# A change to a kernel

A Trainium2 kernel in raw Bass. Each change is traced through the code before it is run; then its result is given, and at the end why.

## The inputs

From the reference program:

~~~python
kernel_name = 'mk_gnn_preln_d2_gnn_r8_844b83'
~~~

The reference program's inputs, by name, type and shape:

~~~text
x: float32 [6250, 512]
src: int32 [100000]
dst: int32 [100000]
edge_attr_8: float32 [100000, 8]
L0_gnn_W: float32 [512, 512]
L0_gnn_b: float32 [512]
L0_gnn_w_att_src: float32 [8, 64]
L0_gnn_w_att_dst: float32 [8, 64]
L1_gnn_W_self: float32 [512, 512]
L1_gnn_W_neigh: float32 [512, 512]
L1_gnn_bias: float32 [512]
L1_gnn_gamma: float32 [512]
L1_gnn_beta: float32 [512]
~~~

## The kernel

This version passes the check below. Parts that the changes do not touch are left out, as marked.

~~~python
import concourse.bass as bass
from concourse import mybir
from contextlib import ExitStack
F32 = mybir.dt.float32
F32R = mybir.dt.float32r
BF16 = mybir.dt.bfloat16
I32 = mybir.dt.int32
ALU = mybir.AluOpType
ACT = mybir.ActivationFunctionType
AX = mybir.AxisListType
N_NODES, N_EDGES, DIM, HEADS = 6250, 100000, 512, 8
HEAD_DIM = DIM // HEADS
P = 128
KC = DIM // P
NT = -(-N_NODES // P)
LAST_ROWS = N_NODES - (NT - 1) * P
CHUNKS = P // HEADS
TILES = -(-N_EDGES // (P * CHUNKS)) * CHUNKS
TPC = TILES // CHUNKS
CHUNK = TPC * P
PAIRS = TILES // 2
LAST_PAIR = (N_EDGES - 1) // (2 * P)
ROWS = TILES // 8
ROW_EDGES = 8 * P
FULL_ROWS = N_EDGES // ROW_EDGES
REST = N_EDGES - FULL_ROWS * ROW_EDGES
FULL_TILES = N_EDGES // P
BUCKETS = NT + 1
PAD_DST = 8000
BIG = 1e38
EPS = 1e-5
SLOPE = 0.2
RING = 8
WEIGHED, WORK = 5, 3
AHEAD = 2
GW = 2 * DIM
EW = HEADS + 1
COUNT_STEPS, PLACE_STEPS = 8, 17
CODE = 512
def wait(eng, sem, value):
    if not (isinstance(value, int) and value <= 0):
        eng.wait_ge(sem, value)
def ring(buf, u, depth, width):
    return buf[:, bass.ds((u % depth) * width, width)]
def gnn_kernel(nc, x, src, dst, dist, w0t, b0, att_src, att_dst, wst, wnt, bias, gamma, beta, out):
    h_tab = nc.dram_tensor("h_tab", (NT * P, DIM), F32).ap()
    es_tab = nc.dram_tensor("es_tab", (NT * P, HEADS), F32).ap()
    x1_tab = nc.dram_tensor("x1_tab", (NT * P, DIM), F32).ap()
    h1_tab = nc.dram_tensor("h1_tab", (NT * P, DIM), F32).ap()
    dst_tab = nc.dram_tensor("dst_tab", (TILES * P, 1), I32).ap()
    src_tab = nc.dram_tensor("src_tab", (TILES * P, 1), I32).ap()
    dist_tab = nc.dram_tensor("dist_tab", (TILES * P, HEADS), F32).ap()
    ctx = ExitStack()
    with ctx:
        def sb(name, shape, dt=F32):
            return ctx.enter_context(nc.sbuf_tensor(name, shape, dt))
        def sem(name):
            return ctx.enter_context(nc.semaphore(name))
# ... lines 59 to 68 left out
        row_b0 = sb("row_b0", [P, DIM])
        row_as = sb("row_as", [P, DIM])
        row_ad = sb("row_ad", [P, DIM])
        src_e = sb("src_e", [P, TILES + 2 * (RING + 1)], I32)
        src_g = sb("src_g", [P, TILES], I32)
        dst_e = sb("dst_e", [P, TILES])
        same = sb("same", [P, CHUNK + 1], BF16)
        ex_buf = sb("ex_buf", [P, TILES * EW])
        coef = sb("coef", [P, (TILES + 2) * HEADS])
        scan = sb("scan", [P, CHUNK])
        idx_ring = sb("idx_ring", [P, RING * 2], I32)
        xt = [sb(f"xt{k}", [P, DIM]) for k in range(2)]
        hn = [sb(f"hn{k}", [P, DIM]) for k in range(2)]
        hT = [sb(f"hT{k}", [P, DIM]) for k in range(2)]
        ho = [sb(f"ho{k}", [P, DIM]) for k in range(2)]
# ... lines 84 to 108 left out
        st_i = [sb(f"st_i{k}", [P, CHUNKS], I32) for k in range(2)]
# ... lines 110 to 113 left out
        one = sb("one", [1, P])
# ... lines 115 to 120 left out
        with nc.sbuf_tensor("edf", [P, 2 * CHUNK], F32) as edf:
            pass
        with nc.sbuf_tensor("msg", [P, WEIGHED * GW], F32) as msg:
# ... lines 124 to 126 left out
        mT = [sb(f"mT{k}", [P, DIM]) for k in range(2)]
        yo = [sb(f"yo{k}", [P, DIM]) for k in range(2)]
        g_ring = sb("g_ring", [P, RING * GW])
        ps = [ctx.enter_context(nc.psum_tensor(f"bank{b}", [P, 512], F32)) for b in range(8)]
        below = hn[0][0:64, 0:PAIRS]
        src_c = ex_buf[0:ROWS, 0:ROW_EDGES].bitcast(I32)
        dst_c = ex_buf[0:ROWS, ROW_EDGES:2 * ROW_EDGES].bitcast(I32)
        src_cf = ex_buf[0:ROWS, 2 * ROW_EDGES:3 * ROW_EDGES]
        dst_cf = ex_buf[0:ROWS, 3 * ROW_EDGES:4 * ROW_EDGES]
        dst_next = ex_buf[0:ROWS, 4 * ROW_EDGES:5 * ROW_EDGES].bitcast(I32)
        dist_c = edf[0:ROWS, 0:ROW_EDGES * HEADS]
        dst_s = scan[:, :].bitcast(I32)
# ... lines 139 to 145 stand in the diff
        w0 = g_ring[:, late:late + KC * DIM]
        ms, md = ([g_ring[:, late + (KC + 2 * q + k) * DIM:late + (KC + 2 * q + k + 1) * DIM] for k in range(2)]
                  for q in range(2))
        row_bias, row_gamma, row_beta = (scan[:, (2 * KC + q) * DIM:(2 * KC + q + 1) * DIM] for q in range(3))
        ones_r = cont[:, :]
        ex3 = ex_buf[:, :].rearrange("p (t h) -> p t h", h=EW)
        s_w = sem("s_w"); s_row = sem("s_row"); s_ec = sem("s_ec"); s_dist = sem("s_dist"); s_ds = sem("s_ds"); s_w1 = sem("s_w1")
        padded = sem("padded"); p_go = sem("p_go"); v_go = sem("v_go")
        k_id = sem("k_id"); k_cst = sem("k_cst"); k_cf = sem("k_cf")
        e_f = sem("e_f"); e_tr = sem("e_tr"); e_ev = sem("e_ev"); e_same = sem("e_same"); e_sg = sem("e_sg")
        b_mm = sem("b_mm"); b_cnt = sem("b_cnt"); b_tr = sem("b_tr"); b_row = sem("b_row"); b_code = sem("b_code")
        x_in = [sem(f"x_in{k}") for k in range(2)]
        h_out = [sem(f"h_out{k}") for k in range(2)]
        es_out = [sem(f"es_out{k}") for k in range(2)]
        a_st = sem("a_st"); a_mv = sem("a_mv"); a_sd = sem("a_sd"); a_rs = sem("a_rs"); a_nm = sem("a_nm")
        a_h0 = sem("a_h0"); a_tr = sem("a_tr"); a_hT = sem("a_hT"); a_mm = sem("a_mm"); a_hb = sem("a_hb")
        a_h = sem("a_h"); a_ms = sem("a_ms"); a_md = sem("a_md"); a_es = sem("a_es"); a_ed = sem("a_ed")
        d_split = sem("d_split")
        st_in = [sem(f"st_in{k}") for k in range(2)]
        eg_in = [sem(f"eg_in{k}") for k in range(2)]
        es_mv = [sem(f"es_mv{k}") for k in range(2)]
# ... lines 167 to 173 stand in the diff
        done_f0 = sem("done_f0"); done_a0 = sem("done_a0"); done_b0 = sem("done_b0")
        xl = [sem(f"xl{k}") for k in range(2)]
        x1_out = [sem(f"x1_out{k}") for k in range(2)]
        h1_out = [sem(f"h1_out{k}") for k in range(2)]
        f_r9 = sem("f_r9"); f_rr = sem("f_rr"); f_w = sem("f_w"); f_x1 = sem("f_x1"); f_st = sem("f_st")
        f_mv = sem("f_mv"); f_sd = sem("f_sd"); f_rs = sem("f_rs"); f_nm = sem("f_nm"); f_h1 = sem("f_h1")
        numbers = sem("numbers")
        in1 = sem("in1"); idx1 = sem("idx1"); hi1 = sem("hi1"); lo1 = sem("lo1")
# ... lines 182 to 197 left out
        def part_of_coef(first, n):
            return coef[:, first:first + n]
# ... lines 200 to 211 left out
        block = ctx.enter_context(nc.Block())
        def disorder(eng):
            eng.wait_ge(o_flag, 1)
            c = eng.value_load(flag[0:1, 0:1], min_val=0, max_val=N_EDGES)
            return eng.snap(c)
        def sort_tiles(eng, body):
            body(0, P)
            with eng.Fori(1, FULL_TILES) as t:
                body(t, P)
            body(FULL_TILES, N_EDGES - FULL_TILES * P)
        def bounds(eng, d):
            c = eng.value_load(code[0:1, bass.ds(d, 1)], min_val=0, max_val=LAST_PAIR * CODE + LAST_PAIR)
            lo = nc.s_assert_within(c // CODE, 0, LAST_PAIR, skip_runtime_bounds_check_because="a count of pairs")
            hi = nc.s_assert_within(c % CODE, 0, LAST_PAIR, skip_runtime_bounds_check_because="a count of pairs")
            return eng.snap(lo), eng.snap(hi)
        def rest_of(eng, lo, hi, body):
            with eng.If(lo < hi):
                with eng.Fori(lo + 1, hi + 1) as u:
                    body(u)
                eng.nop()
            eng.nop()
        def second_then_rest(eng, lo, hi, second, between, body, after=None, end=None, last=None):
            second_pair = nc.s_assert_within(lo + 1, 1, LAST_PAIR, skip_runtime_bounds_check_because="lo < hi")
            def if_second(step):
                with eng.If(lo < hi):
                    step()
                    eng.nop()
                eng.nop()
# ... lines 240 to 243 left out
            with eng.If(lo + 1 < hi):
                with eng.Fori(lo + 2, hi + 1) as u:
                    body(u)
                eng.nop()
            eng.nop()
            if end:
                end()
            if last:
                if_second(lambda: last(hi))
        def node_tiles(eng, body, peeled=2):
            for d in range(peeled):
                body(d, d % 2)
            with eng.Fori(peeled // 2, NT // 2 - 1) as j:
# ... lines 257 to 260 left out
        def tiles_by_two(eng, body):
            body(0, 0, 0)
            body(1, 1, 0)
            with eng.Fori(1, NT // 2) as j:
                body(2 * j, 0, j)
                body(2 * j + 1, 1, j)
            body(NT - 1, 0, NT // 2)
        def from_tile(d, first):
            return not isinstance(d, int) or d >= first
        def in_tiles(d):
            return not isinstance(d, int) or 0 <= d < NT
        def tile_done(eng, d, lo, done_f, done_b):
            eng.wait_ge(done_f, d)
            eng.wait_ge(done_b, lo + WORK)
# ... lines 275 to 280 stand in the diff
                n, rest = FULL_ROWS * ROW_EDGES * width, REST * width - skip
                sp.dma_start(part[0:FULL_ROWS, :],
# ... lines 283 to 307 stand in the diff
                sp.wait_ge(c_v[0], COUNT_STEPS * t + 1)
                sp.dma_start(dst_col[0:n, :], column(dst, t, n)).then_inc(c_in[0], 16)
            def feed_place(t, n):
                for q in range(3):
                    wait(sp, c_o[q], 16 * t)
                sp.wait_ge(c_v[1], PLACE_STEPS * t + 1)
                sp.dma_start(dst_col[0:n, :], column(dst, t, n)).then_inc(c_in[1], 16)
                sp.dma_start(src_col[0:n, :], column(src, t, n)).then_inc(c_src, 16)
                sp.dma_start(dist_col[0:n, :], dist[bass.ds(t * P, n), :]).then_inc(c_dist, 16)
            fallen = disorder(sp)
            with sp.If(fallen > 0):
# ... lines 319 to 325 left out
                edge_rows(dst_c, dst_sorted, 1, s_ec)
# ... lines 327 to 336 left out
            def load(i, k, n=P):
                sp.wait_ge(a_h0, i - 1)
                sp.dma_start(xt[k][0:n, :], x[bass.ds(i * P, n), :]).then_inc(x_in[k], 16)
# ... lines 340 to 349 left out
            def hand(j, k):
                sp.dma_start(st_i[k][:, :], src_g[:, bass.ds(j * CHUNKS, CHUNKS)]).then_inc(st_in[k], 16)
            def move(j, k, n):
                sp.wait_ge(eg_in[k], 16 * CHUNKS * (n + 1))
                sp.dma_start(es_all[:, bass.ds(j * P, P)], es_r[k][:, :]).then_inc(es_mv[k], 16)
            hand(0, 0)
            hand(1, 1)
            sp.wait_ge(e_ev, 20)
            with sp.Fori(0, TPC // 2 - 1) as j:
# ... lines 359 to 362 left out
            move(TPC - 3, 0, TPC // 2 - 1)
            hand(TPC - 1, 0)
            move(TPC - 2, 1, TPC // 2 - 1)
            move(TPC - 1, 0, TPC // 2)
            with sp.Fori(0, PAIRS // RING) as i:
                for k in range(RING):
                    sp.wait_ge(g_in[k], 32 * (i + 1))
                    sp.sem_inc(in0, 1)
            sp.sem_inc(in0, AHEAD - 1)
            sp.dma_start(ws.rearrange("p (k n) -> p k n", k=KC),
                         wst.rearrange("(k p) n -> p k n", p=P)).then_inc(s_w1, 16)
# ... lines 374 to 389 stand in the diff
            pool.iota(first_i[:, :], pattern=[[P, NT + 1]], base=0, channel_multiplier=0).then_inc(k_cst, 1)
            pool.iota(thr_i[:, :], pattern=[[0, 1]], base=0, channel_multiplier=P).then_inc(k_cst, 1)
            pool.wait_ge(k_id, 2)
            pool.affine_select(out=ident[:, :], in_=ident[:, :], compare_op=ALU.not_equal, fill=1.0, base=0,
                               pattern=[[-1, P]], channel_multiplier=1).then_inc(k_id, 1)
            pool.affine_select(out=pick_last[:, :], in_=pick_last[:, :], compare_op=ALU.not_equal, fill=1.0,
                               base=1 - P, pattern=[[0, 64]], channel_multiplier=1).then_inc(k_id, 1)
            def place(t, n):
# ... lines 398 to 407 left out
            pool.wait_ge(s_row, 48)
            def products(i, k, n):
                pool.wait_ge(a_h, i + 1)
                wait(pool, a_es, i - 1)
                pool.tensor_tensor(ms[k][:, :], ho[k][:, :], row_as[:, :], ALU.mult).then_inc(a_ms, 1)
                wait(pool, a_ed, i - 1)
                pool.tensor_tensor(md[k][:, :], ho[k][:, :], row_ad[:, :], ALU.mult).then_inc(a_md, 1)
# ... lines 415 to 417 left out
            def group(k, n):
                pool.wait_ge(st_in[k], 16 * (n + 1))
                wait(pool, es_mv[k], 16 * n)
                pool.sem_inc(p_go, 1)
                for c in range(CHUNKS):
# ... lines 423 to 427 left out
            with pool.Fori(1, TPC // 2) as j:
                group(0, j)
                group(1, j)
            group(0, TPC // 2)
            def gathers(table, landed, idx_ready, used):
                def pair(i, m):
# ... lines 434 to 437 left out
                    for t in range(2):
                        pool.indirect_dma_start(
                            g_ring[:, k * GW + t * DIM:k * GW + (t + 1) * DIM], None, table,
# ... lines 441 to 453 left out
        @block.scalar
        def _(act):
            def normalise(i, k, n):
                act.wait_ge(a_mv, i + 1)
                act.activation(sd[k][:, :], mv[k][:, 1:2], ACT.Sqrt, bias=eps_c[:, :]).then_inc(a_sd, 1)
                act.wait_ge(a_nm, i + 1)
                wait(act, a_tr, i - 1)
                act.activation(hn[k][:, :], xt[k][:, :], ACT.Relu, bias=nm[k][:, :],
                               scale=rs[k][:, :]).then_inc(a_h0, 1)
# ... lines 463 to 468 stand in the diff
                s = d + u
                act.wait_ge(d_tr, s + 2)
                act.wait_ge(d_mm, s + 1)
                act.copy(ohT_b[:, :], ps[2][:, 0:P].bitcast(BF16)).then_inc(d_cp, 1)
            def tile_d(d, k):
                lo, hi = bounds(act, d)
                step_d(d, lo)
                rest_of(act, lo, hi, lambda u: step_d(d, u))
            act.wait_ge(b_code, 1)
            node_tiles(act, tile_d)
            act.wait_ge(e_same, 3)
            for g in range(0, TPC, 4):
# ... lines 481 to 494 stand in the diff
            def normalise0(d, k):
                act.wait_ge(f_rr, d + 1)
                wait(act, x1_out[k], 8 * (d - k))
                act.copy(rdeg[:, bass.ds(d, 1)], rr[k][:, HEADS:EW])
                for h in range(HEADS):
                    cols = slice(h * HEAD_DIM, (h + 1) * HEAD_DIM)
                    last = act.activation(hn[k][:, cols], ps[k][:, cols], ACT.Copy, scale=rr[k][:, h:h + 1])
                last.then_inc(f_w, 1)
# ... lines 503 to 513 left out
            def tile0(d, k):
# ... lines 515 to 519 left out
                if from_tile(d, 2):
                    sqrt0(d - 2, k)
                    n = LAST_ROWS if isinstance(d, int) and d == NT - 1 else P
                    act.dma_start(xt[k][0:n, :], x[bass.ds(d * P, n), :]).then_inc(xl[k], 16)
# ... lines 524 to 542 left out
            def load_x1(d, k):
                act.dma_start(xt[k][:, :], x1_tab[bass.ds(d * P, P), :]).then_inc(x1l[k], 16)
# ... lines 545 to 551 left out
            def transposed1(d, k):
                act.wait_ge(m_htr, d + 1)
                wait(act, m_self, d - 1)
                act.copy(hT[k][:, :], ps[4][:, :]).then_inc(m_hT, 1)
                act.wait_ge(m_mtr, d + 1)
                wait(act, m_y, d - 1)
                act.copy(mT[k][:, :], ps[5][:, :]).then_inc(m_mT, 1)
# ... lines 559 to 575 left out
            def load_x1(d, k):
                act.dma_start(xt[k][:, :], x1_tab[bass.ds(d * P, P), :]).then_inc(x1l[k], 16)
            def between1(d, k, lo):
                if in_tiles(d - 4):
                    normalise1(d - 4, k)
                if in_tiles(d - 2):
                    transposed1(d - 2, k)
                    if in_tiles(d):
                        load_h1(d, k)
                if in_tiles(d - 5):
                    store1(d - 5, 1 - k)
                if in_tiles(d - 3):
                    load_x1(d - 3, 1 - k)
                    sqrt1(d - 3, 1 - k)
                if in_tiles(d - 1):
# ... lines 591 to 605 left out
            act.wait_ge(s_w1, 80)
        @block.tensor
        def _(pe):
# ... lines 609 to 611 left out
            mm(ps[4][0:1, 0:1], falls[0:ROWS, :], ones_c[0:ROWS, :], start=True, stop=True).then_inc(o_pe, 1)
# ... lines 613 to 628 left out
            pe.nop()
            pe.wait_ge(e_f, 2)
            n = 0
            for part in (dst_cf, src_cf):
                for q in range(2):
                    wait(pe, e_ev, n - 1)
                    for b in range(4):
                        t = part[:, (4 * q + b) * P:(4 * q + b + 1) * P]
                        last = pe.transpose(ps[4 + n % 2][:, b * ROWS:(b + 1) * ROWS], t, ident[0:ROWS, 0:ROWS])
# ... lines 638 to 655 stand in the diff
                for q in range(2):
                    wait(pe, e_ev, n - 1)
                    for h in range(4):
                        t = dist_c[:, b * P * HEADS + 4 * q + h:(b + 1) * P * HEADS:HEADS]
                        last = pe.transpose(ps[4 + n % 2][:, h * ROWS:(h + 1) * ROWS], t, ident[0:ROWS, 0:ROWS])
                    last.then_inc(e_tr, 1)
                    n += 1
            pe.wait_ge(e_ev, 4)
# ... lines 664 to 669 left out
            def step_d(d, u):
# ... lines 671 to 673 left out
                for i in range(2):
                    last = pe.transpose(ps[2][:, i * P // 2:(i + 1) * P // 2].bitcast(BF16),
                                        oh_b[:, i * P:(i + 1) * P], ident_b[:, :])
                last.then_inc(d_tr, 1)
                pe.wait_ge(d_cp, s + 2)
                pe.wait_ge(d_red, s + 1)
                for i in range(2):
                    last = mm(ps[3][:, i * 3 * HEADS:(i + 1) * 3 * HEADS], ohT_b[:, i * P:(i + 1) * P],
                              ed3[:, bass.ds(d * 3 * HEADS, 3 * HEADS)], start=True, stop=True)
                last.then_inc(d_mm, 1)
            def tile_d(d, k):
                lo, hi = bounds(pe, d)
                step_d(d, lo)
                rest_of(pe, lo, hi, lambda u: step_d(d, u))
# ... lines 688 to 710 stand in the diff
                    last = pe.transpose(ps[g // 4 % 2][:, (j - g) * P:(j - g + 1) * P], scan[:, j * P:(j + 1) * P],
                                        ident[:, :])
# ... lines 713 to 719 stand in the diff
                return mm(ps[2 + k][:, 0:EW], one_hot[:, :], ex_buf[:, bass.ds((2 * u + t) * EW, EW)],
                          start=start, stop=True, skip_group_check=True)
            def first0(d, u, k):
                pe.wait_ge(msg0, u + 1)
                pe.wait_ge(hot_f0, d + 1)
                add0(k, oh_first[0], u, 0, True)
                add0(k, oh_first[1], u, 1, False).then_inc(done_f0, 1)
            def step0(u, k):
# ... lines 728 to 741 left out
            pe.wait_ge(s_w1, 80)
            def add1(k, one_hot, u, t, start):
                for part in (hi_r, lo_r):
                    last = mm(ps[k][:, :], one_hot[:, :], part[:, bass.ds((u % WORK) * GW + t * DIM, DIM)],
                              start=start and part is hi_r, stop=True, skip_group_check=True)
                return last
# ... lines 748 to 758 left out
            def transpose1(d, k):
                pe.wait_ge(hl[k], 8 * (d - k) + 16)
                wait(pe, m_hT, d)
                for c in range(KC):
                    last = pe.transpose(ps[4][:, c * P:(c + 1) * P], ho[k][:, c * P:(c + 1) * P], ident[:, :])
                last.then_inc(m_htr, 1)
                pe.wait_ge(m_mn, d + 1)
                wait(pe, m_mT, d)
                for c in range(KC):
                    last = pe.transpose(ps[5][:, c * P:(c + 1) * P], hn[k][:, c * P:(c + 1) * P], ident[:, :])
                last.then_inc(m_mtr, 1)
            def own1(d, k):
# ... lines 771 to 773 left out
                for c in range(KC):
                    last = mm(ps[6 + k][:, :], hT[k][:, c * P:(c + 1) * P], ws[:, c * DIM:(c + 1) * DIM],
                              start=False, stop=False)
                last.then_inc(m_self, 1)
            def neighbours1(d, k):
                pe.wait_ge(m_mT, d + 1)
                for c in range(KC):
                    last = mm(ps[6 + k][:, :], mT[k][:, c * P:(c + 1) * P], wn[:, c * DIM:(c + 1) * DIM],
                              start=False, stop=(c == KC - 1))
                last.then_inc(m_y, 1)
            def tile1(d, k):
# ... lines 785 to 787 left out
                if in_tiles(d - 2):
                    own1(d - 2, k)
                def between():
                    if in_tiles(d - 2):
                        neighbours1(d - 2, k)
                    if in_tiles(d - 1):
                        transpose1(d - 1, 1 - k)
                second_then_rest(pe, lo, hi, lambda u: step1(u, k), between, lambda u: step1(u, k))
            node_tiles(pe, tile1, 4)
            own1(NT - 2, 1)
            neighbours1(NT - 2, 1)
            transpose1(NT - 1, 0)
            own1(NT - 1, 0)
            neighbours1(NT - 1, 0)
        @block.vector
# ... lines 803 to 810 stand in the diff
            copy(iota_f[:, :], iota_i[:, :])
            copy(first_f[:, :], first_i[:, :])
            copy(thr_f[:, :], thr_i[:, :])
            dve.wait_ge(k_id, 4)
            copy(ident_b[:, :], ident[:, :]).then_inc(k_cf, 1)
            dve.memset(ones_c[:, :], 1.0)
            dve.wait_ge(o_in, 64)
            tt(src_cf, dst_c, dst_next, ALU.is_gt).then_inc(o_v, 1)
            dve.wait_ge(o_v, 1)
            dve.tensor_reduce(falls[0:ROWS, :], src_cf, AX.X, ALU.add).then_inc(o_v, 1)
            dve.wait_ge(o_pe, 1)
            copy(flag[:, :], ps[4][0:1, 0:1]).then_inc(o_flag, 1)
            def one_hots(q, t, n, per_tile):
# ... lines 824 to 835 left out
                step(copy(dst_f, dst_col))
                step(ts(above[:, 0:BUCKETS], first_f[:, :], dst_f, None, ALU.is_le, ALU.add, accum_out=n_above))
                step(tt(hi_hot, above[:, 0:BUCKETS], above[:, 1:], ALU.subtract))
                step(ts(n_above, n_above, -float(P), float(P), ALU.mult, ALU.add))
                step(tt(lo_f, n_above, dst_f, ALU.add))
                step(ts(lo_hot, iota_f[:, :], lo_f, None, ALU.is_equal))
                return step
            def count(t, n):
                step = one_hots(0, t, n, COUNT_STEPS)
                dve.wait_ge(c_pe[0], t + 1)
                step(tt(table, table, ps[0][:, 0:BUCKETS], ALU.add))
            def look_up(t, n):
                step = one_hots(1, t, n, PLACE_STEPS)
                step(ts(diag, ident[:, :], dst_f, None, ALU.mult))
                dve.wait_ge(c_pe[1], 2 * t + 1)
                step(copy(lo_hotT, ps[1][:, 0:P]))
                dve.wait_ge(c_pe[1], 2 * t + 2)
                step(tt(picked, hi_hot, ps[2][:, 0:BUCKETS], ALU.mult))
                step(dve.tensor_reduce(base_f, picked, AX.X, ALU.add))
                step(ts(same_dst, ps[3][:, 0:P], dst_f, None, ALU.is_equal))
                step(tt(same_dst, same_dst, lower, ALU.mult))
                step(dve.tensor_reduce(rank_f, same_dst, AX.X, ALU.add))
                step(tt(place_f, base_f, rank_f, ALU.add))
                step(tt(table, table, ps[0][:, 0:BUCKETS], ALU.add))
                step(copy(place_i, place_f))
            with dve.If(disorder(dve) > 0):
                dve.memset(coef[:, :], 0.0).then_inc(o_v, 1)
# ... lines 863 to 866 left out
                ts(lower, iota_f[:, :], float(P), thr_f[:, :], ALU.mult, ALU.is_lt)
                ts(upper, iota_f[:, :], float(P), thr_f[:, :], ALU.mult, ALU.is_gt)
                sort_tiles(dve, count)
                dve.wait_ge(c_sum, 1)
                copy(totals, ps[2][:, 0:BUCKETS]).then_inc(o_v, 1)
                dve.wait_ge(o_v, 4)
                dve.tensor_tensor_scan(sums, ones_m[:, 0:BUCKETS], totals, 0.0, ALU.mult, ALU.add).then_inc(o_v, 1)
                dve.wait_ge(o_v, 5)
                tt(sums, sums, totals, ALU.subtract).then_inc(o_v, 1)
                dve.wait_ge(o_v, 6)
                tt(table, sums, ps[1][:, 0:BUCKETS], ALU.add).then_inc(c_start, 1)
# ... lines 878 to 881 left out
            copy(dst_cf, dst_c).then_inc(e_f, 1)
            copy(src_cf, src_c).then_inc(e_f, 1)
            n = 0
            for part in (dst_e, src_e):
                for q in range(2):
                    dve.wait_ge(e_tr, n + 1)
                    o = part[:, 0:TILES].rearrange("p (a b) -> p b a", b=8)[:, 4 * q:4 * q + 4, :]
                    copy(o, ps[4 + n % 2][:, 0:4 * ROWS].rearrange("p (b a) -> p b a", b=4)).then_inc(e_ev, 1)
                    n += 1
            dve.wait_ge(e_ev, 4)
            copy(src_g[:, :].rearrange("p (j c) -> p j c", c=CHUNKS),
                 src_e[:, 0:TILES].rearrange("p (c j) -> p j c", c=CHUNKS)).then_inc(e_sg, 1)
            dve.wait_ge(s_row, 48)
            def stats(src_t, k, s_st, s_mv, d):
                dve.bn_stats(st[k][:, :], src_t).then_inc(s_st, 1)
                dve.wait_ge(s_st, d + 1)
                dve.sem_inc(v_go, 1)
                dve.bn_aggr(mv[k][:, :], st[k][:, :]).then_inc(s_mv, 1)
            def scale_and_shift(k, s_mv, s_sd, s_rs, s_nm, d):
                dve.wait_ge(s_sd, d + 1)
# ... lines 902 to 910 stand in the diff
                dve.wait_ge(a_mm, i + 1)
                wait(dve, h_out[k], 16 * n)
                wait(dve, a_md, i - 1)
                tt(ho[k][:, :], ps[2 + k][:, :], row_b0[:, :], ALU.add).then_inc(a_hb, 1)
                dve.wait_ge(a_hb, i + 1)
                stt(ho[k][:, :], ho[k][:, :], SLOPE, ho[k][:, :], ALU.mult, ALU.max).then_inc(a_h, 1)
            def head_sums(i, k, n):
                dve.wait_ge(a_ms, i + 1)
                wait(dve, es_out[k], 16 * n)
                dve.tensor_reduce(es_st[k][:, :], ms[k][:, :].rearrange("p (h e) -> p h e", h=HEADS), AX.X,
                                  ALU.add).then_inc(a_es, 1)
# ... lines 922 to 939 stand in the diff
            head_sums(NT - 1, 0, NT // 2)
            for b in range(8):
                for q in range(2):
                    dve.wait_ge(e_tr, n + 1)
                    o = coef[:, 0:TILES * HEADS].rearrange("p (a b h) -> p b h a", b=8, h=HEADS)[:, b, 4 * q:4 * q + 4, :]
                    copy(o, ps[4 + n % 2][:, 0:4 * ROWS].rearrange("p (h a) -> p h a", h=4)).then_inc(e_ev, 1)
                    n += 1
            dve.wait_ge(b_mm, 1)
            ts(below, ps[6][0:64, 0:PAIRS], thr_f[0:64, :], None, ALU.is_lt, ALU.add,
               accum_out=cnt[:, :]).then_inc(b_cnt, 1)
            dve.wait_ge(b_tr, 1)
            copy(bnd_f[:, :], ps[7][0:1, 0:64]).then_inc(b_row, 1)
            dve.wait_ge(b_row, 1)
            stt(code_f[:, 0:63], bnd_f[:, 0:63], float(CODE), bnd_f[:, 1:64], ALU.mult, ALU.add).then_inc(b_row, 1)
            dve.wait_ge(b_row, 2)
            copy(code[:, 0:63], code_f[:, 0:63]).then_inc(b_code, 1)
# ... lines 956 to 959 left out
            copy(parts[:, 0], nodes).then_inc(d_split, 1)
            dve.wait_ge(d_split, 1)
            tt(rest, nodes, parts[:, 0], ALU.subtract).then_inc(d_split, 1)
            dve.wait_ge(d_split, 2)
            copy(parts[:, 1], rest).then_inc(d_split, 1)
            dve.wait_ge(d_split, 3)
            tt(rest, rest, parts[:, 1], ALU.subtract).then_inc(d_split, 1)
            dve.wait_ge(d_split, 4)
            copy(parts[:, 2], rest).then_inc(d_split, 1)
            dve.wait_ge(s_ds, 16 * CHUNKS)
            tt(same[:, 1:CHUNK], dst_s[:, 1:CHUNK], dst_s[:, 0:CHUNK - 1], ALU.is_equal).then_inc(e_same, 1)
            copy(ends[:, 2:3], dst_s[:, 0:1])
            copy(ends[:, 3:4], dst_s[:, CHUNK - 1:CHUNK]).then_inc(e_same, 1)
            dve.wait_ge(e_same, 1)
            ts(same[:, 1:CHUNK], same[:, 1:CHUNK], 2 * BIG, -BIG, ALU.mult, ALU.add).then_inc(e_same, 1)
            dve.memset(same[:, 0:1], BIG)
            dve.memset(same[:, CHUNK:CHUNK + 1], BIG)
            dve.wait_ge(e_tr, 20)
            dve.memset(ed_e, 0.0).then_inc(d_zero, 1)
            dve.memset(ex3[:, :, HEADS:EW], 1.0)
            dve.memset(coef[:, TILES * HEADS:], 0.0)
            def new_numbers(d, k):
                ts(iod[k][:, :], iota_f[:, :], first_f[:, bass.ds(d, 1)], None, ALU.add).then_inc(numbers, 1)
# ... lines 983 to 990 left out
            def add_d(s, u):
                dve.wait_ge(d_mm, s + 2)
                wait(dve, d_add, s)
                dve.tensor_reduce(red[:, :].rearrange("p (i h) -> p i h", i=2),
                                  ps[3][:, 0:6 * HEADS].rearrange("p (i q h) -> p i h q", i=2, q=3), AX.X,
                                  ALU.add).then_inc(d_red, 1)
                dve.wait_ge(d_red, s + 2)
                o = ed_e[:, bass.ds(2 * u * HEADS, 2 * HEADS)]
                tt(o, o, red[:, :], ALU.add).then_inc(d_add, 1)
# ... lines 1000 to 1004 left out
                if not isinstance(d, int) or d >= 1:
                    add_d(d + lo - 1, lo)
                def body(u):
                    hot_d(d, u, k)
                    add_d(d + u - 1, u - 1)
                rest_of(dve, lo, hi, body)
            dve.sem_inc(d_red, 1)
            dve.wait_ge(d_zero, 1)
# ... lines 1013 to 1027 stand in the diff
                ins.then_inc(t_v, 1)
                dve.wait_ge(t_v, v[0])
            def forward(initial):
# ... lines 1031 to 1038 stand in the diff
            link(dve.memset(cont[:, :], -BIG))
            link(dve.memset(kl[:, :], -BIG))
            dve.wait_ge(t_pe, 1)
            link(copy(rows[:, :], ps[2][0:1, :]))
            first_mx, last_mx, first_d, last_d = (rows[:, q * P:(q + 1) * P] for q in range(4))
            link(tt(cont[:, HEADS:P], first_d[:, HEADS:P], last_d[:, 0:P - HEADS], ALU.is_equal))
            link(ts(cont[:, HEADS:P], cont[:, HEADS:P], 2 * BIG, -BIG, ALU.mult, ALU.add))
            link(tt(one[:, :], first_d, last_d, ALU.is_equal))
            link(ts(one[:, :], one[:, :], 2 * BIG, -BIG, ALU.mult, ALU.add))
            link(tt(kl[:, :], cont[:, :], one[:, :], ALU.min))
            for h in range(HEADS):
                last = dve.tensor_tensor_scan(outr[:, h::HEADS], kl[:, h::HEADS], last_mx[:, h::HEADS], -BIG,
                                              ALU.min, ALU.max)
            link(last)
            link(dve.memset(inits[0][:, :], -BIG))
            link(tt(inits[0][:, HEADS:P], cont[:, HEADS:P], outr[:, 0:P - HEADS], ALU.min))
            link(dve.memset(kl[:, :], -BIG))
            link(tt(kl[:, 0:P - HEADS], cont[:, HEADS:P], one[:, 0:P - HEADS], ALU.min))
            for h in range(HEADS):
                last = dve.tensor_tensor_scan(outr[:, h::HEADS][:, ::-1], kl[:, h::HEADS][:, ::-1],
                                              first_mx[:, h::HEADS][:, ::-1], -BIG, ALU.min, ALU.max)
# ... lines 1060 to 1089 stand in the diff
                   ring(g_ring, u, RING, GW).rearrange("p (a e) -> p a e", e=HEAD_DIM),
                   coef[:, bass.ds(2 * u * HEADS, 2 * HEADS)].unsqueeze(2).to_broadcast([P, 2 * HEADS, HEAD_DIM]),
                   ALU.mult).then_inc(msg0, 1)
            def hot_first(walk, d, u, k, bufs, ready, done):
                wait(dve, done, d)
                wait_numbers(walk, d)
                one_hot(bufs[0][:, :], k, u, 0)
                one_hot(bufs[1][:, :], k, u, 1).then_inc(ready, 1)
            def hot_rest(u, k, bufs, ready_a, ready_b, done_a, done_b):
# ... lines 1099 to 1108 left out
            def moments0(d, k):
                dve.wait_ge(f_w, d + 1)
                dve.wait_ge(xl[k], 8 * (d - k) + 16)
                tt(hn[k][:, :], hn[k][:, :], xt[k][:, :], ALU.add).then_inc(f_x1, 1)
# ... lines 1113 to 1117 left out
            def tile0(d, k):
# ... lines 1119 to 1121 left out
                def between():
# ... lines 1123 to 1126 left out
                    if in_tiles(d + 1):
                        new_numbers(d + 1, 1 - k)
                def end():
                    if in_tiles(d + 1):
# ... lines 1131 to 1136 left out
                second_then_rest(dve, lo, hi, hots, between, body, end=end, last=lambda u: weigh(u + AHEAD))
# ... lines 1138 to 1147 left out
            def new_pair1(u):
                dve.wait_ge(hi1, u + 1)
                tt(ring(lo_r, u, WORK, GW), ring(g_ring, u, RING, GW), ring(hi_r, u, WORK, GW).bitcast(F32),
                   ALU.subtract).then_inc(lo1, 1)
# ... lines 1152 to 1154 left out
            def final1(d, k):
                dve.wait_ge(n_yn, d + 1)
                tt(yo[k][:, :], yo[k][:, :], row_gamma[:, :], ALU.mult).then_inc(n_g, 1)
                dve.wait_ge(n_g, d + 1)
                tt(yo[k][:, :], yo[k][:, :], row_beta[:, :], ALU.add).then_inc(n_b, 1)
                dve.wait_ge(n_b, d + 1)
                dve.wait_ge(x1l[k], 8 * (d - k) + 16)
                tt(yo[k][:, :], yo[k][:, :], xt[k][:, :], ALU.add).then_inc(n_o, 1)
            def between1(d, k):
                if in_tiles(d - 3):
                    moments1(d - 3, 1 - k)
                if in_tiles(d - 4):
                    final1(d - 4, k)
                if in_tiles(d - 3):
                    scale_and_shift(1 - k, n_mv, n_sd, n_rs, n_nm, d - 3)
            def tile1(d, k):
# ... lines 1171 to 1176 left out
                def between():
                    between1(d, k)
                    if in_tiles(d + 1):
# ... lines 1180 to 1192 left out
def kernel(x, src, dst, edge_attr_8, L0_gnn_W, L0_gnn_b, L0_gnn_w_att_src, L0_gnn_w_att_dst,
# ... lines 1194 to 1197 left out
    arrays = {
        "x": np.asarray(x), "src": np.asarray(src), "dst": np.asarray(dst), "dist": np.asarray(edge_attr_8),
        "w0t": np.asarray(L0_gnn_W).T, "b0": np.asarray(L0_gnn_b),
        "att_src": np.asarray(L0_gnn_w_att_src).reshape(-1), "att_dst": np.asarray(L0_gnn_w_att_dst).reshape(-1),
# ... lines 1202 to 1208 left out
    out = nc.dram_tensor("out", (N_NODES, DIM), F32, kind="ExternalOutput").ap()
    gnn_kernel(nc, *args, out)
    return run_bass_kernel_spmd(nc, [arrays], core_ids=[0]).results[0]["out"]
~~~

## The check

Each version is built for the chip and then run in the instruction-level simulator with its race detector on. The run must end, and the outputs must be finite and agree with the reference within bounds. A version can fail by a data race, a semaphore race, a deadlock, NaN or inf, wrong values, a read of memory that it has not written, or a refusal by the build. The simulator fills memory that was never written with NaN and refuses most reads of bytes that still belong to an earlier tile. The race detector takes semaphore waits and drains, with what follows from them, as order. Queue order serves between TensorE's matmuls and transposes, except in the row-tile case below; on another engine it does not order a compute instruction's write after an earlier compute instruction's read, whatever the distance. It also counts as data races, when nothing orders them, two engines on one PSUM bank and 32-partition quadrant, reads included; two matmuls from different row tiles of one tiling mode into one bank and quadrant; and two Pool instructions in which different Q7 cores both read or both write the same 16 partitions, the cores being counted from each operand's start partition. A wait on an engine's compute instruction covers its earlier compute instructions. Most reads of SBUF or PSUM bytes last written under another tensor's name are refused, padding included.

## Change 1, to the kernel above

~~~diff
--- before.py
+++ after.py
@@ -139,7 +139,6 @@
         ed_e = edf[:, 0:CHUNK]
         es_all = edf[:, CHUNK:2 * CHUNK]
         fwd = edf[:, CHUNK:2 * CHUNK]
-        mx_e = edf[:, CHUNK:2 * CHUNK]
         ws = scan[:, 0:KC * DIM]
         wn = scan[:, KC * DIM:2 * KC * DIM]
         late = RING * GW - 2 * KC * DIM
@@ -167,7 +166,7 @@
         d_oh = sem("d_oh"); d_tr = sem("d_tr"); d_cp = sem("d_cp"); d_mm = sem("d_mm")
         d_red = sem("d_red"); d_add = sem("d_add"); d_zero = sem("d_zero")
         t_tr = sem("t_tr"); t_cp = sem("t_cp"); t_x = sem("t_x"); t_v = sem("t_v"); t_pe = sem("t_pe")
-        t_bt = sem("t_bt"); t_z = sem("t_z"); t_e = sem("t_e"); t_ex = sem("t_ex"); t_co = sem("t_co")
+        t_bt = sem("t_bt"); t_z = sem("t_z"); t_f = sem("t_f"); t_sum = sem("t_sum"); t_ex = sem("t_ex"); t_co = sem("t_co")
         g_in = [sem(f"g_in{k}") for k in range(RING)]
         in0 = sem("in0"); idx0 = sem("idx0"); msg0 = sem("msg0")
         hot_f0 = sem("hot_f0"); hot_a0 = sem("hot_a0"); hot_b0 = sem("hot_b0")
@@ -275,6 +274,8 @@
         def slot_free(eng, firsts, u, done_f, done_b):
             wait(eng, done_f, firsts)
             wait(eng, done_b, u)
+        def load_row(eng, row, of, signal):
+            eng.dma_start(row[:, :], of.rearrange("(a n) -> a n", a=1).to_broadcast([P, DIM])).then_inc(signal, 16)
         @block.sync
         def _(sp):
             def edge_rows(part, of, width, signal, skip=0):
@@ -283,25 +284,19 @@
                              of[skip:n + skip].rearrange("(r e) -> r e", r=FULL_ROWS)).then_inc(signal, 16)
                 sp.dma_start(part[FULL_ROWS:FULL_ROWS + 1, 0:rest],
                              of[n + skip:n + skip + rest].rearrange("(r e) -> r e", r=1)).then_inc(signal, 16)
+            sp.dma_start(xt[0][:, :], x[0:P, :]).then_inc(x_in[0], 16)
             sp.wait_ge(padded, 5)
             edge_rows(dst_c, dst, 1, o_in)
             edge_rows(dst_next, dst, 1, o_in, skip=1)
-            sp.dma_start(xt[0][:, :], x[0:P, :]).then_inc(x_in[0], 16)
-            sp.dma_start(w0[:, :].rearrange("p (k n) -> p k n", k=KC),
-                         w0t.rearrange("(k p) n -> p k n", p=P)).then_inc(s_w, 16)
             sp.dma_start(xt[1][:, :], x[P:2 * P, :]).then_inc(x_in[1], 16)
             def edge_loads(dst, src, dist):
                 edge_rows(src_c, src, 1, s_ec)
                 edge_rows(dist_c, dist.rearrange("e h -> (e h)"), HEADS, s_dist)
-                for row, of in ((row_b0, b0), (row_as, att_src), (row_ad, att_dst)):
-                    load_row(row, of, s_row)
                 for c in range(CHUNKS):
                     n = min(CHUNK, N_EDGES - c * CHUNK)
                     sp.dma_start(dst_s[c * HEADS:(c + 1) * HEADS, 0:n],
                                  dst[c * CHUNK:c * CHUNK + n].rearrange("(a n) -> a n", a=1)
                                  .to_broadcast([HEADS, n])).then_inc(s_ds, 16)
-            def load_row(row, of, signal):
-                sp.dma_start(row[:, :], of.rearrange("(a n) -> a n", a=1).to_broadcast([P, DIM])).then_inc(signal, 16)
             def column(of, t, n):
                 return of[bass.ds(t * P, n)].rearrange("(p a) -> p a", a=1)
             def feed_count(t, n):
@@ -374,16 +369,16 @@
             sp.dma_start(wn.rearrange("p (k n) -> p k n", k=KC),
                          wnt.rearrange("(k p) n -> p k n", p=P)).then_inc(s_w1, 16)
             for row, of in ((row_bias, bias), (row_gamma, gamma), (row_beta, beta)):
-                load_row(row, of, s_w1)
+                load_row(sp, row, of, s_w1)
             with sp.Fori(0, PAIRS // RING) as i:
                 for k in range(RING):
                     sp.wait_ge(g_in[k], 32 * (i + 1) + 32 * (PAIRS // RING))
                     sp.sem_inc(in1, 1)
         @block.gpsimd
         def _(pool):
-            pool.memset(dst_c, PAD_DST).then_inc(padded, 1)
-            pool.memset(src_c, 0).then_inc(padded, 1)
-            pool.memset(dst_next, PAD_DST).then_inc(padded, 1)
+            pool.memset(dst_c[96:ROWS, REST:], PAD_DST).then_inc(padded, 1)
+            pool.memset(src_c[96:ROWS, REST:], 0).then_inc(padded, 1)
+            pool.memset(dst_next[96:ROWS, REST - 1:], PAD_DST).then_inc(padded, 1)
             pool.memset(ident[:, :], 0.0).then_inc(k_id, 1)
             pool.memset(pick_last[:, :], 0.0).then_inc(k_id, 1)
             pool.iota(iota_i[:, :], pattern=[[1, P]], base=0, channel_multiplier=0).then_inc(k_cst, 1)
@@ -463,6 +458,10 @@
                 act.wait_ge(a_tr, i + 1)
                 wait(act, a_mm, i - 1)
                 act.copy(hT[k][:, :], ps[k][:, :]).then_inc(a_hT, 1)
+            act.dma_start(w0[:, :].rearrange("p (k n) -> p k n", k=KC),
+                         w0t.rearrange("(k p) n -> p k n", p=P)).then_inc(s_w, 16)
+            for row, of in ((row_b0, b0), (row_as, att_src), (row_ad, att_dst)):
+                load_row(act, row, of, s_row)
             act.wait_ge(k_cf, 1)
             tiles_by_two(act, normalise)
             def step_d(d, u):
@@ -481,14 +480,18 @@
                 m = min(4, TPC - g)
                 act.wait_ge(t_tr, g // 4 + 1)
                 act.copy(scan[:, g * P:(g + m) * P], ps[g // 4 % 2][:, 0:m * P]).then_inc(t_cp, 1)
-            act.wait_ge(t_e, 1)
-            act.activation(ex3[:, :, 0:HEADS], ex3[:, :, 0:HEADS], ACT.Exp).then_inc(t_ex, 1)
             def stage(u, ready):
                 act.copy(idx_ring[:, bass.ds((u % RING) * 2, 2)], src_e[:, bass.ds(2 * u, 2)]).then_inc(ready, 1)
+            act.wait_ge(t_v, 22)
             for u in range(RING):
                 stage(u, idx0)
             for k in range(2):
                 act.dma_start(xt[k][:, :], x[k * P:(k + 1) * P, :]).then_inc(xl[k], 16)
+            e_by_group = ex3[:, :, 0:HEADS].rearrange("p (c j) h -> p j c h", j=TPC)
+            for g in range(0, TPC, 4):
+                act.wait_ge(t_z, g // 4 + 1)
+                some = e_by_group[:, g:min(g + 4, TPC)]
+                act.activation(some, some, ACT.Exp).then_inc(t_ex, 1)
             def new_pair0(u):
                 act.wait_ge(in0, u + 1)
                 stage(u + RING, idx0)
@@ -638,18 +641,22 @@
                     last.then_inc(e_tr, 1)
                     n += 1
             pe.wait_ge(s_w, 16)
-            def project(i, k, n):
+            def transpose_in(i, k):
                 pe.wait_ge(a_h0, i + 1)
                 wait(pe, a_hT, i - 1)
                 for c in range(KC):
                     last = pe.transpose(ps[k][:, c * P:(c + 1) * P], hn[k][:, c * P:(c + 1) * P], ident[:, :])
                 last.then_inc(a_tr, 1)
+            def project(i, k, n):
+                if in_tiles(i + 1):
+                    transpose_in(i + 1, 1 - k)
                 pe.wait_ge(a_hT, i + 1)
                 wait(pe, a_hb, i - 1)
                 for c in range(KC):
                     last = mm(ps[2 + k][:, :], hT[k][:, c * P:(c + 1) * P], w0[:, c * DIM:(c + 1) * DIM],
                               start=(c == 0), stop=(c == KC - 1))
                 last.then_inc(a_mm, 1)
+            transpose_in(0, 0)
             tiles_by_two(pe, project)
             pe.wait_ge(s_dist, 32)
             for b in range(8):
@@ -688,23 +695,23 @@
             pe.wait_ge(b_code, 1)
             pe.sem_inc(d_cp, 1)
             node_tiles(pe, tile_d)
-            for k in range(2):
-                pe.wait_ge(es_mv[k], 16 * ((TPC + 1 - k) // 2))
+            e_by_group = ex3[:, :, 0:HEADS].rearrange("p (c j) h -> p j c h", j=TPC)
             for g in range(0, TPC, 4):
+                pe.wait_ge(t_x, g // 4 + 1)
                 wait(pe, t_cp, g // 4 - 1)
                 for j in range(g, min(g + 4, TPC)):
-                    last = pe.transpose(ps[g // 4 % 2][:, (j - g) * P:(j - g + 1) * P], es_all[:, j * P:(j + 1) * P],
+                    last = pe.transpose(ps[g // 4 % 2][:, (j - g) * P:(j - g + 1) * P], e_by_group[:, j],
                                         ident[:, :])
                 last.then_inc(t_tr, 1)
-            pe.wait_ge(t_v, 6)
+            pe.wait_ge(t_v, 5)
             for q in range(4):
                 last = pe.transpose(ps[2][0:1, q * P:(q + 1) * P], ends[:, q:q + 1], ident[:, :])
             last.then_inc(t_pe, 1)
-            pe.wait_ge(t_v, 20)
+            pe.wait_ge(t_v, 19)
             for q in range(2):
                 last = pe.transpose(ps[3][:, q:q + 1], inits[q][0:1, :], ident[0:1, 0:1])
             last.then_inc(t_pe, 1)
-            pe.wait_ge(t_v, 23)
+            pe.wait_ge(t_v, 22)
             for g in range(0, TPC, 4):
                 wait(pe, t_z, g // 4 - 1)
                 for j in range(g, min(g + 4, TPC)):
@@ -713,7 +720,7 @@
                 last.then_inc(t_bt, 1)
             pe.sem_inc(done_a0, 1)
             pe.sem_inc(done_b0, WORK)
-            pe.wait_ge(t_co, 1)
+            pe.wait_ge(t_co, -(-TPC // 4))
             def add0(k, one_hot, u, t, start):
                 mm(ps[k][:, :], one_hot[:, :], msg[:, bass.ds((u % WEIGHED) * GW + t * DIM, DIM)],
                    start=start, stop=True, skip_group_check=True)
@@ -803,8 +810,8 @@
         def _(dve):
             tt, ts, stt = nc.vector.tensor_tensor, nc.vector.tensor_scalar, nc.vector.scalar_tensor_tensor
             copy = nc.vector.tensor_copy
-            dve.memset(dist_c, 0.0).then_inc(padded, 1)
-            dve.memset(dst_s[96:P, :], PAD_DST).then_inc(padded, 1)
+            dve.memset(dist_c[96:ROWS, REST * HEADS:], 0.0).then_inc(padded, 1)
+            dve.memset(dst_s[96:P, N_EDGES - (CHUNKS - 1) * CHUNK:], PAD_DST).then_inc(padded, 1)
             dve.memset(eps_c[:, :], EPS)
             dve.memset(src_e[:, TILES:], 0)
             dve.wait_ge(k_cst, 3)
@@ -902,9 +909,10 @@
                 dve.reciprocal(rs[k][:, :], sd[k][:, :]).then_inc(s_rs, 1)
                 dve.wait_ge(s_rs, d + 1)
                 stt(nm[k][:, :], mv[k][:, 0:1], -1.0, rs[k][:, :], ALU.mult, ALU.mult).then_inc(s_nm, 1)
-            def norm_stats(i, k, n):
+            def moments(i, k, n):
                 dve.wait_ge(x_in[k], 16 * (n + 1))
                 stats(xt[k][:, :], k, a_st, a_mv, i)
+            def shift(i, k):
                 wait(dve, a_h0, i - 1)
                 scale_and_shift(k, a_mv, a_sd, a_rs, a_nm, i)
             def head_terms(i, k, n):
@@ -922,18 +930,23 @@
                 dve.wait_ge(a_md, i + 1)
                 dve.tensor_reduce(ed_n[:, bass.ds(i * HEADS, HEADS)],
                                   md[k][:, :].rearrange("p (h e) -> p h e", h=HEADS), AX.X, ALU.add).then_inc(a_ed, 1)
-            norm_stats(0, 0, 0)
-            norm_stats(1, 1, 0)
+            moments(0, 0, 0)
+            shift(0, 0)
+            moments(1, 1, 0)
+            shift(1, 1)
             head_terms(0, 0, 0)
-            norm_stats(2, 0, 1)
+            moments(2, 0, 1)
             head_sums(0, 0, 0)
+            shift(2, 0)
             head_terms(1, 1, 0)
             with dve.Fori(1, NT // 2) as j:
-                norm_stats(2 * j + 1, 1, j)
+                moments(2 * j + 1, 1, j)
                 head_sums(2 * j - 1, 1, j - 1)
+                shift(2 * j + 1, 1)
                 head_terms(2 * j, 0, j)
-                norm_stats(2 * j + 2, 0, j + 1)
+                moments(2 * j + 2, 0, j + 1)
                 head_sums(2 * j, 0, j)
+                shift(2 * j + 2, 0)
                 head_terms(2 * j + 1, 1, j)
             head_sums(NT - 2, 1, NT // 2 - 1)
             head_terms(NT - 1, 0, NT // 2)
@@ -1013,15 +1026,30 @@
             dve.wait_ge(b_code, 1)
             node_tiles(dve, tile_d)
             add_d(NT - 1 + LAST_PAIR, LAST_PAIR)
-            for k in range(2):
-                dve.wait_ge(es_mv[k], 16 * ((TPC + 1 - k) // 2))
+            by_group = "p (c j h) -> p j c h"
+            e_by_group = ex3[:, :, 0:HEADS].rearrange("p (c j) h -> p j c h", j=TPC)
+            es_by_group = es_all.rearrange("p (j c h) -> p j c h", c=CHUNKS, h=HEADS)
+            ed_by_group = ed_e.rearrange(by_group, c=CHUNKS, h=HEADS)
             dve.wait_ge(d_add, NT + LAST_PAIR)
-            by_group = "p (c j h) -> p j c h"
-            tt(ex3[:, :, 0:HEADS].rearrange("p (c j) h -> p j c h", j=TPC),
-               es_all.rearrange("p (j c h) -> p j c h", c=CHUNKS, h=HEADS),
-               ed_e.rearrange(by_group, c=CHUNKS, h=HEADS), ALU.add).then_inc(t_x, 1)
-            dve.wait_ge(t_cp, -(-TPC // 4))
             dve.wait_ge(e_same, 3)
+            def forward_piece(g):
+                dve.wait_ge(t_cp, g // 4 + 1)
+                cols = slice(g * P, min(g + 4, TPC) * P)
+                dve.tensor_tensor_scan(fwd[:, cols], same[:, cols], scan[:, cols],
+                                       fwd[:, g * P - 1:g * P] if g else -BIG, ALU.min, ALU.max).then_inc(t_f, 1)
+                dve.wait_ge(t_f, g // 4 + 1)
+            for g in range(0, TPC, 4):
+                m = min(4, TPC - g)
+                sel = slice(g, g + m)
+                for k in range(2):
+                    dve.wait_ge(es_mv[k], 16 * ((g + m + 1 - k) // 2))
+                tt(e_by_group[:, sel], es_by_group[:, sel], ed_by_group[:, sel], ALU.add).then_inc(t_sum, 1)
+                dve.wait_ge(t_sum, g // 4 + 1)
+                stt(e_by_group[:, sel], e_by_group[:, sel], SLOPE, e_by_group[:, sel],
+                    ALU.mult, ALU.max).then_inc(t_x, 1)
+                if g:
+                    forward_piece(g - 4)
+            forward_piece(g)
             v = [0]
             def link(ins):
                 v[0] += 1
@@ -1031,8 +1059,6 @@
                 return dve.tensor_tensor_scan(fwd, same[:, 0:CHUNK], scan[:, :], initial, ALU.min, ALU.max)
             def backward(o, initial):
                 return dve.tensor_tensor_scan(o[:, ::-1], same[:, CHUNK:0:-1], fwd[:, ::-1], initial, ALU.min, ALU.max)
-            dve.wait_ge(t_x, 1)
-            link(forward(-BIG))
             link(copy(ends[:, 1:2], fwd[:, CHUNK - 1:CHUNK]))
             link(backward(fwd, -BIG))
             link(copy(ends[:, 0:1], fwd[:, 0:1]))
@@ -1060,30 +1086,29 @@
             link(last)
             link(dve.memset(inits[1][:, :], -BIG))
             link(tt(inits[1][:, 0:P - HEADS], cont[:, HEADS:P], outr[:, HEADS:P], ALU.min))
-            assert v[0] == 20
+            assert v[0] == 19
             dve.wait_ge(t_pe, 2)
             link(copy(init_c[:, :], ps[3][:, 0:2]))
             link(forward(init_c[:, 0:1]))
             link(backward(scan[:, :], init_c[:, 1:2]))
-            assert v[0] == 23
-            n_g4 = -(-TPC // 4)
-            for g in range(0, TPC, 4):
+            assert v[0] == 22
+            pieces = range(0, TPC, 4)
+            coef_by_group = coef[:, 0:TILES * HEADS].rearrange(by_group, c=CHUNKS, h=HEADS)
+            dve.wait_ge(e_ev, 20)
+            def weights(g):
+                sel = slice(g, min(g + 4, TPC))
+                dve.wait_ge(t_ex, g // 4 + 1)
+                tt(coef_by_group[:, sel], coef_by_group[:, sel], e_by_group[:, sel], ALU.mult).then_inc(t_co, 1)
+            for g in pieces:
                 m = min(4, TPC - g)
                 dve.wait_ge(t_bt, g // 4 + 1)
-                sel = slice(g, g + m)
-                tt(mx_e.rearrange(by_group, c=CHUNKS, h=HEADS)[:, sel],
+                tt(e_by_group[:, g:g + m], e_by_group[:, g:g + m],
                    ps[g // 4 % 2][:, 0:m * P].rearrange("p (j c h) -> p j c h", c=CHUNKS, h=HEADS),
-                   ed_e.rearrange(by_group, c=CHUNKS, h=HEADS)[:, sel], ALU.add).then_inc(t_z, 1)
-            dve.wait_ge(t_z, n_g4)
-            link(stt(mx_e, mx_e, SLOPE, mx_e, ALU.mult, ALU.max))
-            e8 = ex3[:, :, 0:HEADS]
-            link(stt(e8, e8, SLOPE, e8, ALU.mult, ALU.max))
-            tt(e8, e8, mx_e.rearrange("p (t h) -> p t h", h=HEADS), ALU.subtract).then_inc(t_e, 1)
-            dve.wait_ge(t_ex, 1)
-            c8 = coef[:, 0:TILES * HEADS].rearrange("p (t h) -> p t h", h=HEADS)
-            dve.wait_ge(e_ev, 20)
-            tt(c8, c8, e8, ALU.mult).then_inc(t_co, 1)
-            dve.wait_ge(t_co, 1)
+                   ALU.subtract).then_inc(t_z, 1)
+                if g:
+                    weights(g - 4)
+            weights(g)
+            dve.wait_ge(t_co, len(pieces))
             def weigh(u):
                 dve.wait_ge(in0, u + 1)
                 tt(ring(msg, u, WEIGHED, GW).rearrange("p (a e) -> p a e", e=HEAD_DIM),
~~~

### Trace

1. Hunks in order.
   - `mx_e` is dropped. `t_e` becomes `t_f` and `t_sum`.
   - `load_row` moves out and takes an engine.
   - SP issues `xt[0]` before the `padded` wait. The `w0` and row loads move to ACT.
   - The Pool pads shrink to `[96:ROWS, REST:]`, that of `dst_next` to `[96:ROWS, REST - 1:]`; the DVE pads of `dist_c` and `dst_s` shrink too.
   - ACT waits `t_v` 22 before staging, then does Exp by pieces.
   - PE gets `transpose_in` one tile ahead. It transposes `e_by_group[:, j]` instead of `es_all`, and its `t_v` thresholds become 5, 19, 22.
   - DVE splits `norm_stats`, computes e in 13 pieces with scan pieces into `fwd`, subtracts in place from `ps`, and multiplies `coef` by pieces (`t_co` 13).

2. Constants. TILES = 784, TPC = 49, CHUNK = 6272, ROWS = 98, FULL_ROWS = 97, REST = 672, NT = 49, PAIRS = 392.

3. Do the smaller pads leave a hole? `edge_rows` writes rows 0..96 whole and row 97 columns 0..671. The pad covers rows 96..97 from 672. With `skip=1`, rest = 671 and the pad starts at 671. For `dist_c`, 672*8 = 5376 on both sides. For `dst_s`, c = 15 has n = 100000 - 94080 = 5920 on partitions 120..127, and the pad runs from 5920 on 96..127. The padded cells of row 96 and of partitions 96..119 are rewritten by DMAs issued after `sp.wait_ge(padded, 5)`, which still counts 3 + 2. No hole.

4. Start partitions of the Pool writes. Before, `dst_c`, `src_c` and `dst_next` started at 0, like `ident`, `pick_last` and the iotas. Now three memsets start at 96 with two partitions. The check counts Q7 cores from each operand's start partition, so core 0 writes partitions 96 and 97. The next instruction is `pool.memset(ident[:, :], 0.0)`, start 0, where core 6 writes partitions 96..111. Is there a wait between them? The first printed Pool wait is `pool.wait_ge(k_id, 2)`, after `pick_last` and all the iotas. The memset of `dst_next` increments `padded`, on which Pool does not wait here. The Trainium skill's GPSIMD page says consecutive Pool instructions are not a barrier between Q7 cores: a core starts N+1 when its own share of N is finished. The check's rule speaks of the same 16 partitions, reads against reads included, so different bytes do not excuse the pair. Different cores both write partitions 96..111, unordered.

5. Early loads. `xt[0]` has no earlier printed user. `w0` lies at `g_ring` 4096..6143. PE waits `s_w` 16; Pool and DVE wait `s_row` 48 = 3*16. Nothing printed writes those bytes earlier.

6. Project pipeline. PE order is T0, T1, M0, T2, M1, ..., T48, M47, M48; `in_tiles(49)` is false at the end. T1 needs `a_h0` 2, hence `shift(1, 1)`, which stands before `head_terms(0)`. M1 follows T2, which needs `shift(2, 0)`, placed before `head_terms(1)`. In the middle, j = 10: `shift(21)` precedes `head_terms(20)`, which needs M20 after T21. At j = 23, `shift(48)` precedes `head_terms(47)`. Banks: T(i) into `ps[k]` waits `a_hT` i-1, which covers the copy of i-2. `hT[k]` is protected by `a_mm` i-1. There is no cycle among the printed lines. The store order in SP's omitted lines cannot be checked.

7. Does `moments` overwrite `mv[k]` too early? `x_in` of tile i follows `load`, which waits `a_h0` i-1; that implies `a_nm` of i-2. `shift` keeps the `a_h0` wait before `rs[k]` is rewritten. Closed.

8. E pieces. For g = 0, `es_mv` waits are 32 and 32; for g = 24, 14 and 14 moves; for g = 48, m = 1, 25 and 24 moves, the totals. Pool's `wait(pool, es_mv[k], 16 * n)` serialises moves of one parity, so intermediate counts mean landed data. `fwd` shares the columns of `es_all`: piece g-4 writes columns whose reader has passed its `t_sum` wait. The scan's initial column is covered by the `t_f` wait. `same[:, 0:1]` is covered by the later `d_zero` wait.

9. PE reads e after `t_x`; DVE rewrites e only after all `t_cp`, hence after `t_tr`. The values hold: leaky ReLU is increasing and ed is constant within a destination, so the maximum of e equals the old transformed maximum. The 3-D transpose operand is 16*8 = 128 elements along the partition; no printed check refuses it.

10. `t_v` counts. Removing the first link shifts 6 to 5, 20 to 19 and 23 to 22. `ends` columns are written by links 1 and 3, and `inits` by 19. The backward scan is 22, after which neither `fwd` nor `ed_e` is read, so ACT may release gathers at 22. `w0`, `ms` and `md` were consumed before `t_pe` 2.

11. Tail. Exp piece g waits `t_z` g/4+1; `weights` waits `t_ex`. PE waits 13 and DVE waits `len(pieces)` = 13. PE's reuse of `ps[0]` and `ps[1]` waits `t_z` g/4-1, then `t_co`. Closed.

12. Weighing. The dataflow rewrite holds in the printed lines. What stands is step 4: Pool writes starting at 96 beside writes starting at 0 with no wait, on every schedule and at the start of the program. The forecast is a data race between the small pad memsets and the memset of `ident`. The remaining doubt is whether the detector demands overlapping bytes.

Verdict before the run: it fails with a data race (chance of passing: 40 in 100).

### Result

The version was refused by the build.

~~~text
AssertionError: matmul: the stationary operand (lhsT) lowers to [[7056, 128], [441, 16], [1, 8]], which must be a [K, M] pattern with exactly one free dimension (got 3 dims including the partition dim); slice or rearrange lhsT so its free dims merge (the compiler back end: "RHS AP can only have one free dimension")
  line 1235, in kernel: gnn_kernel(nc, *args, out)
  line 610, in gnn_kernel: @block.tensor
  line 703, in _: last = pe.transpose(ps[g // 4 % 2][:, (j - g) * P:(j - g + 1) * P], e_by_group[:, j],
~~~

## Trying a fix

The message refuses the stationary operand `e_by_group[:, j]` of `pe.transpose`. Its pattern has 128 partitions, then 16 steps of 441 = TPC * EW = 49 * 9 elements, then 8 adjacent heads. A run of 8 does not reach the next 441, so these two free dimensions cannot merge, while lhsT may have one. The change set this off by replacing `es_all[:, j * P:(j + 1) * P]`. Step 9 counted 128 elements and missed this limit. The repair needs contiguous (j c h) columns holding activated e. `es_all` has that layout, and its piece is spent once `t_sum` is reached; `fwd` takes those columns only after `t_cp`. No other printed transpose has two free dimensions. The build stopped before step 4's unordered Pool memsets could be tested, so a `padded` wait closes them too.

~~~diff
--- before.py
+++ after.py
@@ -380,4 +380,5 @@
             pool.memset(src_c[96:ROWS, REST:], 0).then_inc(padded, 1)
             pool.memset(dst_next[96:ROWS, REST - 1:], PAD_DST).then_inc(padded, 1)
+            pool.wait_ge(padded, 5)
             pool.memset(ident[:, :], 0.0).then_inc(k_id, 1)
             pool.memset(pick_last[:, :], 0.0).then_inc(k_id, 1)
@@ -696,10 +697,9 @@
             pe.sem_inc(d_cp, 1)
             node_tiles(pe, tile_d)
-            e_by_group = ex3[:, :, 0:HEADS].rearrange("p (c j) h -> p j c h", j=TPC)
             for g in range(0, TPC, 4):
                 pe.wait_ge(t_x, g // 4 + 1)
                 wait(pe, t_cp, g // 4 - 1)
                 for j in range(g, min(g + 4, TPC)):
-                    last = pe.transpose(ps[g // 4 % 2][:, (j - g) * P:(j - g + 1) * P], e_by_group[:, j],
+                    last = pe.transpose(ps[g // 4 % 2][:, (j - g) * P:(j - g + 1) * P], es_all[:, j * P:(j + 1) * P],
                                         ident[:, :])
                 last.then_inc(t_tr, 1)
@@ -1045,7 +1045,9 @@
                     dve.wait_ge(es_mv[k], 16 * ((g + m + 1 - k) // 2))
                 tt(e_by_group[:, sel], es_by_group[:, sel], ed_by_group[:, sel], ALU.add).then_inc(t_sum, 1)
-                dve.wait_ge(t_sum, g // 4 + 1)
+                dve.wait_ge(t_sum, g // 2 + 1)
                 stt(e_by_group[:, sel], e_by_group[:, sel], SLOPE, e_by_group[:, sel],
-                    ALU.mult, ALU.max).then_inc(t_x, 1)
+                    ALU.mult, ALU.max).then_inc(t_sum, 1)
+                dve.wait_ge(t_sum, g // 2 + 2)
+                copy(es_by_group[:, sel], e_by_group[:, sel]).then_inc(t_x, 1)
                 if g:
                     forward_piece(g - 4)
~~~

Each stationary operand becomes 128 adjacent floats. `t_sum` now rises twice per piece, matching g // 2 + 1 and g // 2 + 2. The copy precedes PE's read through `t_x`, and `t_tr` then `t_cp` order that read before `fwd` overwrites the columns. No tensor is added. Pool waits for three own and two DVE increments, the same five SP awaits, so no cycle arises. The main risk is a hidden fault in the other rewritten parts or in left-out lines; passing is the likelier outcome. Chance of passing: 76 in 100.

The patched version was refused by the build.

~~~text
AssertionError: scalar_tensor_tensor: in0 lowers to [[7056, 128], [9, 4], [441, 16], [1, 8]], which has 3 free dimensions of more than one element; the compiler back end takes at most two besides the partition dimension (contiguous dimensions merge: slice or rearrange the operand so that they do, or issue one scalar_tensor_tensor per outer index) (the compiler back end: "ScalarTensorTensor instruction requires 2D or 3D inputs")
  line 1237, in kernel: gnn_kernel(nc, *args, out)
  line 809, in gnn_kernel: @block.vector
  line 1048, in _: stt(e_by_group[:, sel], e_by_group[:, sel], SLOPE, e_by_group[:, sel],
~~~

### A second try, on top of the first

The first fault is gone: the build passes the transposes and now refuses a DVE line that the lhsT refusal hid. `scalar_tensor_tensor` takes two free dimensions beside the partitions. Its in0, `e_by_group[:, sel]`, has three that do not merge: 4 tiles at step EW = 9, 16 chunks at 441 = 49 * 9, and 8 heads at 1. The change set this off by cutting the former `e8`, two free dimensions, into pieces. Columns g * P to (g + m) * P of `es_all` are one contiguous run in (j c h) order. The repair sums into those columns with `tt`, which the passing kernel already used on three, applies the slope there, and copies to `e_by_group`. That copy reads the columns which `forward_piece` overwrites, so the scan must wait for it. The other printed `stt` operands keep at most two.

~~~diff
--- before.py
+++ after.py
@@ -1035,4 +1035,5 @@
             def forward_piece(g):
                 dve.wait_ge(t_cp, g // 4 + 1)
+                dve.wait_ge(t_sum, g // 2 + 2)
                 cols = slice(g * P, min(g + 4, TPC) * P)
                 dve.tensor_tensor_scan(fwd[:, cols], same[:, cols], scan[:, cols],
@@ -1044,10 +1045,10 @@
                 for k in range(2):
                     dve.wait_ge(es_mv[k], 16 * ((g + m + 1 - k) // 2))
-                tt(e_by_group[:, sel], es_by_group[:, sel], ed_by_group[:, sel], ALU.add).then_inc(t_sum, 1)
+                tt(es_by_group[:, sel], es_by_group[:, sel], ed_by_group[:, sel], ALU.add).then_inc(t_sum, 1)
                 dve.wait_ge(t_sum, g // 2 + 1)
-                stt(e_by_group[:, sel], e_by_group[:, sel], SLOPE, e_by_group[:, sel],
-                    ALU.mult, ALU.max).then_inc(t_sum, 1)
-                dve.wait_ge(t_sum, g // 2 + 2)
-                copy(es_by_group[:, sel], e_by_group[:, sel]).then_inc(t_x, 1)
+                e_cols = es_all[:, g * P:(g + m) * P]
+                stt(e_cols, e_cols, SLOPE, e_cols, ALU.mult, ALU.max).then_inc(t_x, 1)
+                dve.wait_ge(t_x, g // 4 + 1)
+                copy(e_by_group[:, sel], es_by_group[:, sel]).then_inc(t_sum, 1)
                 if g:
                     forward_piece(g - 4)
~~~

The slope operands are now one run of 512 or 128 elements. `t_x` orders the slope before both PE's transpose and the copy. `t_sum` still rises twice per piece, 26 in all, and `forward_piece` waits for its second count beside `t_cp`, closing both earlier reads of its columns. PE and DVE only read there together, and no cycle forms. What remains is whether the copy and the Exp by pieces may carry three free dimensions, and faults in left-out lines. Chance of passing: 77 in 100.

The patched version passed the check.

The run confirms that the build takes the contiguous transpose input, the slope on `e_cols`, and the copy and Exp on three free dimensions; the patched version was not run on a chip. The patch cures both refusals. It gives up summing straight into `ex3` and adds a DVE copy per piece. `pool.wait_ge(padded, 5)` also holds Pool for two DVE memsets. No run tested the version without that wait; its ground is the check's stated rule.

## Why change 1 failed

Two build rules decide the case, and both come from the messages. A stationary operand may have exactly one free dimension, and a `scalar_tensor_tensor` operand at most two. Before the change both held: PE read a contiguous slice of `es_all`, and the slope ran over all tiles of `e8`, or over the contiguous `mx_e`. In `ex3`, whose rows are 9 wide, fixing j leaves two free dimensions that do not merge, against the first rule; cutting j into pieces leaves three, against the second.

On a chip. The build refuses this version, so no program exists and nothing reaches a chip.

The trace in hindsight. Step 9 visited the transpose operand and passed it with "no printed check refuses it", taking the absence of a printed rule for legality. The removed operand was a contiguous slice of 128 columns. Comparing the two would have shown a new shape for PE's input, with one more free dimension. Step 8 followed the order of the pieces but not the shape that a cut gives the `stt` operands, where the second refusal lay.

Step 12 then said that the rewrite "holds in the printed lines", which is false for these two printed operands, and ranked a run-time race first, though a refusal by the build precedes any run.

The pair in step 4 was never run without a wait. By the check's stated rule, Pool memsets starting at 96 beside `pool.memset(ident[:, :], 0.0)` are a race, with core 0 and core 6 on the same 16 partitions. The patched version orders them with `pool.wait_ge(padded, 5)`, so its pass leaves open whether the detector would have reported the pair. The counts in steps 3, 8, 10 and 11 hold on recount for the version that the trace read.

To carry over. When a change points a PE transpose or matmul at a rearranged view, write its stationary input as [step, count] pairs and test whether the free dimensions merge into one. A head slice of 8 from rows of 9 does not merge. Do the same for each `scalar_tensor_tensor` operand, which may keep two.
